# A change to a kernel

A Trainium2 kernel in Tile. Each change is traced through the code before it is run; then its result is given, and at the end why.

## The inputs

From the reference program:

~~~python
kernel_name = 'mk_cond_resid_d2_seqx_r8_66e575'
~~~

The reference program's inputs, by name, type and shape:

~~~text
x: float32 [8, 128, 512]
itok_B_0_15: int32 [8]
itok_Bx16_0_63: int32 [8, 16]
itok_B_207_1644: int32 [8]
L0_cond_weight: float32 [16, 512, 512]
L1_cond_Wq: float32 [4096, 512]
L1_cond_Wk: float32 [1024, 512]
L1_cond_Wv: float32 [1024, 512]
L1_cond_Wo: float32 [512, 4096]
L1_cond_q_norm_w: float32 [128]
L1_cond_k_norm_w: float32 [128]
L1_cond_k_cache: float32 [64, 32, 8, 128]
L1_cond_v_cache: float32 [64, 32, 8, 128]
~~~

## The kernel

This version passes the check below.

~~~python
import math
from contextlib import ExitStack
import numpy as np
import concourse.bass as bass
import concourse.tile as tile
from concourse import mybir
from concourse.masks import make_identity
from concourse._compat import with_exitstack
FP = mybir.dt.float32
I32 = mybir.dt.int32
AF = mybir.ActivationFunctionType
ALU = mybir.AluOpType
AX = mybir.AxisListType
PSUM = bass.MemoryType.PSUM
P = 128
B = 8
S = 128
HID = 512
KC = HID // P
D = 128
HQ, HK = 32, 8
REP = HQ // HK
PAGES, PSIZE, NPP = 64, 32, 16
L = NPP * PSIZE
LC = L // P
LA = L + S
Q4 = P // 4
NC = LA // P
QK = LA // 4
NADAPT = 16
G = 4
GK = HK // G
GQ = HQ // G
THETA = 10000.0
EPS = 1e-6
SCALE = 1.0 / float(np.sqrt(D))
FAR = 1e30
TWO_PI_1 = 6.28125
TWO_PI_2 = math.floor((2 * math.pi - TWO_PI_1) * 2**20) / 2**20
TWO_PI_3 = 2 * math.pi - TWO_PI_1 - TWO_PI_2
ROUND = 1.5 * 2**23
PI_BELOW = 3.1415925
@with_exitstack
def lora_then_paged_attention(
    ctx: ExitStack,
    tc: tile.TileContext,
    x: bass.AP,
    adapter_ids: bass.AP,
    block_table: bass.AP,
    seqlens: bass.AP,
    lora_w: bass.AP,
    wq: bass.AP,
    wk: bass.AP,
    wv: bass.AP,
    wo: bass.AP,
    q_norm_w: bass.AP,
    k_norm_w: bass.AP,
    k_cache: bass.AP,
    v_cache: bass.AP,
    inv_freq: bass.AP,
    out: bass.AP,
):
    nc = tc.nc
    H2 = D // 2
    GW = GK * D
    def pool(name, bufs=1, **kw):
        return ctx.enter_context(tc.tile_pool(name=name, bufs=bufs, **kw))
    const = pool("const")
    wts = pool("wts")
    stage = pool("stage", 3)
    facing = pool("facing", 2)
    lora = pool("lora")
    cache = pool("cache")
    values_p = pool("values", 2)
    news = pool("news", 3)
    work = pool("work")
    probs = pool("probs", 3)
    turned = pool("turned", 2)
    pts = pool("pts")
    small = pool("small", 2)
    xch = pool("xch", 3, space=bass.MemoryType.DRAM)
    ps_sc = pool("ps_sc", 2, space=PSUM)
    ps_mm = pool("ps_mm", 4, space=PSUM)
    ctx.enter_context(tc.manual_schedule())
    ids_i = const.tile([P, B], I32, name="ids_i")
    acc = [const.tile([P, HID], FP, name=f"acc_{b}") for b in range(B)]
    x1T = [const.tile([P, KC, S], FP, name=f"x1T_{b}") for b in range(B)]
    def load_x(b, eng=None):
        (eng or nc.sync).dma_start(out=acc[b], in_=x[b])
    load_x(0, nc.scalar)
    len_i = const.tile([P, B], I32, name="len_i")
    nc.scalar.dma_start(out=len_i, in_=seqlens.partition_broadcast(P))
    ivf = const.tile([P, H2], FP, name="ivf")
    nc.scalar.dma_start(out=ivf, in_=inv_freq.partition_broadcast(P))
    def weight_rows(kind, g, n, m=1):
        if kind == "kv":
            src = wk if n < 2 else wv
            lo = g * GW + (n % 2) * P
            return src[lo : lo + m * P, :]
        if kind in ("q0", "q1"):
            lo = (g * GQ + 4 * int(kind[1])) * D + n * P
            return wq[lo : lo + m * P, :]
        half = int(kind[1])
        lo = (g * GQ + 4 * half) * D
        return wo[n * P : (n + m) * P, lo : lo + 4 * D]
    raw = {}
    first = {}
    for kind, pl, tag in (("kv", turned, "tp"), ("lora", turned, "tp"), ("q0", pts, "pT")):
        t = pl.tile([P, 4, REP, QK], FP, tag=tag, name=f"raw_{kind}")
        first[kind] = t.rearrange("p a r k -> p (a r k)")[:, 0 : 4 * HID]
    t = wts.tile([P, 4, 4, 4, Q4], FP, tag="o1", name="raw_q1")
    first["q1"] = t.rearrange("p n b c j -> p (n b c j)")
    def load_first(kind, n, m, eng):
        eng.dma_start(
            out=first[kind][:, n * 512 : (n + m) * 512].rearrange("p (n i) -> p n i", n=m),
            in_=weight_rows(kind, 0, n, m).rearrange("(n p) i -> p n i", p=P),
        )
        for k in range(n, n + m):
            raw[kind, 0, k] = first[kind][:, k * 512 : (k + 1) * 512]
    lraw = {}
    def load_lora(b, dst):
        n = nc.values_load(
            adapter_ids.unsqueeze(0)[:, b : b + 1],
            engines=[mybir.EngineType.SP],
            min_val=0,
            max_val=NADAPT - 1,
            skip_runtime_bounds_check_because="an adapter's number is below the number of adapters",
        )
        lraw[b] = dst
        nc.sync.dma_start(
            out=dst.rearrange("p (j i) -> p j i", j=4),
            in_=lora_w[bass.ds(n, 1), :, :].rearrange("m (p j) i -> p (m j) i", j=4),
        )
    def lora_tile(b):
        t = lora.tile([P, 4, REP, QK], FP, tag="raw", name=f"lraw_{b}")
        return t.rearrange("p a r k -> p (a r k)")[:, 0 : 4 * HID]
    load_lora(0, first["lora"])
    load_first("kv", 0, 2, nc.sync)
    load_first("kv", 2, 2, nc.scalar)
    load_first("q0", 0, 4, nc.sync)
    load_x(1)
    load_lora(1, lora_tile(1))
    load_first("q1", 0, 4, nc.sync)
    load_x(2)
    for k in range(2):
        for n in range(4):
            t = (acc, x1T)[k][B - 4 + n]
            raw[f"o{k}", 0, n] = t if k == 0 else t.rearrange("p c s -> p (c s)")
            nc.sync.dma_start(out=raw[f"o{k}", 0, n], in_=weight_rows(f"o{k}", 0, n))
    nc.scalar.dma_start(out=ids_i, in_=adapter_ids.partition_broadcast(P))
    bt_i = work.tile([P, 4, S], I32, tag="oT0", name="bt_i")
    bt_i = bt_i.rearrange("p a s -> p (a s)")[:, 0 : 4 * B * LC].rearrange("p (c q) -> p c q", q=4)
    nc.scalar.dma_start(
        out=bt_i.rearrange("p c q -> p (c q)"),
        in_=block_table.rearrange("b n -> (b n)").partition_broadcast(P),
    )
    wn = const.tile([P, 2, D], FP, name="wn")
    par = const.tile([P, 1], I32, name="par")
    nc.gpsimd.iota(par, pattern=[[0, 1]], base=0, channel_multiplier=1)
    ident = const.tile([P, P], FP, name="ident")
    make_identity(nc, ident)
    inner = const.tile([P, 1], FP, name="inner")
    quad = const.tile([P, 1], FP, name="quad")
    for a in range(4):
        rows = slice(Q4 * a, Q4 * a + Q4)
        nc.gpsimd.iota(
            inner[rows, :],
            pattern=[[0, 1]],
            base=0,
            channel_multiplier=1,
            allow_small_or_imprecise_dtypes=True,
        )
        nc.gpsimd.memset(quad[rows, :], float(a))
    key_no = const.tile([P, 4, LC, Q4], FP, name="key_no")
    nc.gpsimd.iota(
        key_no,
        pattern=[[1, 4], [P, LC], [4, Q4]],
        base=0,
        channel_multiplier=0,
        allow_small_or_imprecise_dtypes=True,
    )
    mhalf = const.tile([P, GQ + GK], FP, name="mhalf")
    nc.gpsimd.memset(mhalf, -0.5)
    masks = [const.tile([P, 4, NC, Q4], FP, name=f"mask_{n}") for n in range(2)]
    for m in masks:
        nc.gpsimd.memset(m[:, :, LC, :], 0.0)
    nc.gpsimd.dma_start(out=wn[:, 1, :], in_=k_norm_w.partition_broadcast(P))
    nc.gpsimd.dma_start(out=wn[:, 0, :], in_=q_norm_w.partition_broadcast(P))
    lora_ix = const.tile([P, B], I32, name="lora_ix")
    lora_rows = lora_w.rearrange("m (p j) i -> (m p) (j i)", j=4)
    def gather_lora(b):
        lraw[b] = lora_tile(b)
        nc.gpsimd.indirect_dma_start(
            out=lraw[b],
            out_offset=None,
            in_=lora_rows,
            in_offset=bass.IndirectOffsetOnAxis(ap=lora_ix[:, b : b + 1], axis=0),
        )
    steps = [(g, b) for g in range(G) for b in range(B)]
    last = len(steps) - 1
    TR = 0.11
    turns_at = {}
    def at(i, s, early, f, n=4):
        turns_at.setdefault((i + s // 8, s % 8), []).append((early, n * TR, f))
    for i, (g, b) in enumerate(steps):
        if i == 0:
            at(i, 1, True, lambda: turn_x1(1))
            at(i, 3, False, lambda: turn_q(0, 1))
            at(i, 7, False, lambda: turn_q(1, 0))
            for n, h in enumerate((5, 6, 6, 7)):
                at(i, h, False, lambda n=n: turn_weights(("o0", 0, n)))
            for n, h in enumerate((7, 8, 9, 10)):
                at(i, h, False, lambda n=n: turn_weights(("o1", 0, n)))
        if i == last:
            at(i - 1, 6, False, lambda: turn_q(last, 0))
            at(i, 2, True, lambda: turn_q(last, 1))
        at(i, 2, True, lambda i=i: turn_k(i, 1), 1)
        if i < last:
            at(i, 6 if i else 7, False, lambda i=i: turn_k(i + 1, 0), 1)
        if g == 0 and b + 2 < B:
            at(i, 0, True, lambda b=b: turn_x(b + 2))
            for c in range(KC):
                at(i, c if i else c + 2, False, lambda b=b, c=c: turn_lora(b + 2, c))
            at(i, 8 if i else 9, True, lambda b=b: turn_x1(b + 2))
    for turns in turns_at.values():
        turns.sort(key=lambda t: not t[0])
    turns_of, turn_when, reads_at = [], {}, {}
    def read_at(slot, key):
        reads_at.setdefault(slot, []).append(key)
    for g in range(1, G):
        before = 8 * B * (g - 1)
        for k, kind in enumerate(("kv", "q0", "q1")):
            for n in range(4):
                turn_when[before + 9 + 5 * (4 * k + n) // 2] = len(turns_of)
                turns_of.append((kind, g, n))
                read_at(before + 8 * (B - 2) + (2, 4, 6)[k] + n, (kind, g, n))
        for n, slot in enumerate((39, 42, 45, 62, 64, 66, 68, 70)):
            key = (f"o{n // 4}", g, n % 4)
            turn_when[before + slot] = len(turns_of)
            turns_of.append(key)
            read_at(8 * (B * g + 1) + n - n // 4 * 2, key)
    loaded = [0]
    def load_next(eng=nc.scalar):
        if loaded[0] < len(turns_of):
            key = turns_of[loaded[0]]
            loaded[0] += 1
            t = stage.tile([P, 512], FP, tag="st", name="st_{}_{}_{}".format(*key))
            eng.dma_start(out=t, in_=weight_rows(*key))
            raw[key] = t
    val_ix = const.tile([P, G, B * LC], I32, name="val_ix")
    key_ix = const.tile([P, G, B * LC], I32, name="key_ix")
    rows_of = {}
    def row_parts():
        sel = const.tile([P, 3], FP, name="sel")
        for k in range(3):
            nc.vector.tensor_scalar(sel[:, k : k + 1], inner, 8.0 * (k + 1), None, ALU.is_ge)
        sk = const.tile([P, 1], FP, name="sk")
        nc.vector.scalar_tensor_tensor(
            out=sk, in0=inner, scalar=4.0, in1=quad, op0=ALU.mult, op1=ALU.add
        )
        for k in range(3):
            nc.vector.scalar_tensor_tensor(
                out=sk, in0=sel[:, k : k + 1], scalar=-32.0, in1=sk, op0=ALU.mult, op1=ALU.add
            )
        nc.vector.tensor_scalar(sk, sk, float(G), None, ALU.mult)
        sv = const.tile([P, 1], FP, name="sv")
        nc.vector.tensor_scalar(sv, inner, float(G), None, ALU.mult)
        temp = work.tile([P, 4, S], FP, tag="oT1", name="pages").rearrange("p h d -> p (h d)")
        bt_f = temp[:, 0 : 4 * B * LC].rearrange("p (c q) -> p c q", q=4)
        rows_of.update(sel=sel, sk=sk, sv=sv, bt_f=bt_f)
        for k, name in enumerate(("key", "step", "val")):
            rows_of[name] = temp[:, (4 + k) * B * LC : (5 + k) * B * LC]
    def row_numbers():
        sel, sk, sv, bt_f = (rows_of[n] for n in ("sel", "sk", "sv", "bt_f"))
        key, step, val = (rows_of[n] for n in ("key", "step", "val"))
        nc.vector.tensor_copy(bt_f, bt_i)
        for k in range(3):
            nc.gpsimd.tensor_tensor(step, bt_f[:, :, k + 1], bt_f[:, :, k], ALU.subtract)
            nc.gpsimd.tensor_scalar(step, step, sel[:, k : k + 1], 1.0, ALU.mult, ALU.mult)
            nc.gpsimd.tensor_tensor(key, key if k else bt_f[:, :, 0], step, ALU.add)
        nc.gpsimd.tensor_scalar(key, key, float(PSIZE * G), sk, ALU.mult, ALU.add)
        for r in range(4):
            rows = slice(32 * r, 32 * r + 32)
            nc.gpsimd.tensor_scalar(
                val[rows, :], bt_f[rows, :, r], float(PSIZE * G), sv[rows, :], ALU.mult, ALU.add
            )
    def row_tables(groups):
        for g in groups:
            nc.vector.tensor_scalar(key_ix[:, g, :], rows_of["key"], float(g), None, ALU.add)
            nc.vector.tensor_scalar(val_ix[:, g, :], rows_of["val"], float(g), None, ALU.add)
    CW = const.tile([P, 2, B, D], FP, name="CW")
    SW = const.tile([P, 2, B, D], FP, name="SW")
    len_f = const.tile([P, B], FP, name="len_f")
    rope = {}
    def table_set(func):
        nc.scalar.activation(rope["one"], rope["one"], func)
    rope["one"] = const.tile([P, 1], FP, name="one")
    nc.gpsimd.memset(rope["one"], 0.0)
    def rope_angles():
        nc.vector.tensor_copy(len_f, len_i)
        par_f = const.tile([P, 1], FP, name="par_f")
        nc.vector.tensor_copy(par_f, par)
        pos = const.tile([P, B], FP, name="pos")
        nc.vector.tensor_scalar(pos, len_f, par_f, None, ALU.add)
        def temp(tag):
            t = work.tile([P, 4, D], FP, tag=tag, name=f"rope_{tag}")
            return t.rearrange("p h (u d) -> p (h u) d", u=2)
        ang, turns, sin, cos = temp("q0"), temp("q1"), temp("tq0"), temp("sw")
        nc.vector.tensor_tensor(
            ang,
            pos.unsqueeze(2).to_broadcast([P, B, H2]),
            ivf.unsqueeze(1).to_broadcast([P, B, H2]),
            ALU.mult,
        )
        nc.vector.tensor_scalar(turns, ang, 1.0 / (2 * math.pi), ROUND, ALU.mult, ALU.add)
        nc.vector.tensor_scalar(turns, turns, ROUND, None, ALU.subtract)
        for part in (TWO_PI_1, TWO_PI_2, TWO_PI_3):
            nc.vector.scalar_tensor_tensor(
                out=ang, in0=turns, scalar=-part, in1=ang, op0=ALU.mult, op1=ALU.add
            )
        nc.vector.tensor_scalar(ang, ang, PI_BELOW, -PI_BELOW, ALU.min, ALU.max)
        nc.scalar.activation(sin, ang, AF.Sin)
        nc.scalar.activation(cos, ang, AF.Abs)
        rope["sin"], rope["cos"] = sin, cos
    def rope_cos():
        cos = rope["cos"]
        nc.vector.tensor_scalar(cos, cos, -1.0, math.pi / 2, ALU.mult, ALU.add)
        nc.scalar.activation(cos, cos, AF.Sin)
        table_set(AF.Exp)
    def rope_table(n):
        sin, cos = rope["sin"], rope["cos"]
        if n == 0:
            nc.vector.tensor_scalar(wn[:, 0, :], wn[:, 0, :], -SCALE, None, ALU.mult)
        w1 = wn[:, n, 0:H2].unsqueeze(1).to_broadcast([P, B, H2])
        w2 = wn[:, n, H2:D].unsqueeze(1).to_broadcast([P, B, H2])
        nc.vector.tensor_tensor(SW[:, n, :, H2:D], sin, w1, ALU.mult)
        nc.vector.scalar_tensor_tensor(
            out=SW[:, n, :, 0:H2], in0=sin, scalar=-1.0, in1=w2, op0=ALU.mult, op1=ALU.mult
        )
        nc.vector.tensor_tensor(CW[:, n, :, 0:H2], cos, w1, ALU.mult)
        nc.vector.tensor_tensor(CW[:, n, :, H2:D], cos, w2, ALU.mult)
    pending, later, to_write = [], [], []
    UNIT = 0.86
    def transposed(name, blocks, dsts, copy=None, spare=False):
        if spare:
            t = ps_sc.tile([P, 1024], FP, tag="sc", name=name)[:, 0:HID]
        else:
            t = ps_mm.tile([P, HID], FP, tag="mm", name=name)
        t = t.rearrange("p (c n) -> p c n", c=4)
        for j, blk in enumerate(blocks):
            nc.tensor.transpose(t[:, j, :], blk, ident)
        for dst, lo, n in dsts:
            (copy or nc.scalar.copy)(dst, t[:, lo : lo + n, :])
    def chunks(ap):
        return [ap[:, c * P : (c + 1) * P] for c in range(KC)]
    wT = {}
    def turn_weights(key, copy=nc.scalar.copy):
        kind, a, n = key
        if n == 0:
            wT[kind] = wts.tile([P, 4, 4, 4, Q4], FP, tag=kind, name=f"w_{kind}_{a}")
        t = ps_mm.tile([P, HID], FP, tag="mm", name="wt_{}_{}_{}".format(*key))
        rows = raw.pop(key)
        for c in range(KC):
            nc.tensor.transpose(t[:, c * P : (c + 1) * P], rows[:, c * P : (c + 1) * P], ident)
        copy(
            wT[kind][:, n, :, :, :].rearrange("p b c j -> p c b j"),
            t.rearrange("p (c b j) -> p c b j", c=4, b=4),
        )
    def weights_of(kind, c):
        return wT[kind].rearrange("p n b c j -> p (n b) c j")[:, :, c, :]
    w_dram = {}
    def send_weights(kind, a, n):
        t = facing.tile([P, 4, 4, Q4], FP, tag="tw", name=f"tw_{kind}_{a}_{n}")
        nc.vector.transpose(t, raw.pop((kind, a, n)).rearrange("p (c i a) -> p a c i", c=4, a=4))
        if n == 0:
            w_dram[kind, a] = xch.tile([4, 4, P, 4 * Q4], FP, tag=f"xw_{kind}", name=f"xw_{kind}_{a}")
        return lambda: nc.scalar.dma_start(
            out=w_dram[kind, a][n].rearrange("b (i a) x -> (b i) (a x)", a=4),
            in_=t.rearrange("p a c j -> p (a c j)"),
        )
    def receive_weights(kind, a, n):
        if n == 0:
            wT[kind] = wts.tile([P, 4, 4, 4, Q4], FP, tag=kind, name=f"w_{kind}_{a}")
        nc.scalar.dma_start(
            out=wT[kind][:, n, :, :, :].rearrange("p b c j -> p b (c j)"),
            in_=w_dram[kind, a][n].rearrange("b p x -> p b x"),
        )
    def turn_lora(b, c, copy=None, spare=False):
        if c == 0:
            wT["lora"] = lora.tile([P, KC, 4, P], FP, tag="wT", name=f"wT_{b}")
        rows = lraw[b].rearrange("p (j i) -> p j i", j=4)
        transposed(
            f"lw_{b}_{c}",
            [rows[:, j, c * P : (c + 1) * P] for j in range(4)],
            [(wT["lora"][:, c, :, :], 0, 4)],
            copy,
            spare,
        )
    def turn_x(b, copy=None):
        transposed(f"x_{b}", chunks(acc[b]), [(x1T[b], 0, 4)], copy)
    def turn_x1(b, copy=None):
        transposed(f"x1_{b}", chunks(acc[b]), [(x1T[b], 0, 4)], copy)
    def group(name, pieces, after, width=HID):
        y = [None]
        def piece(k, operands):
            if k == 0:
                if len(pending) > 1:
                    run(pending)
                y[0] = ps_mm.tile([P, HID], FP, tag="mm", name=name)[:, 0:width]
            lhsT, rhs = operands()
            nc.tensor.matmul(y[0], lhsT=lhsT, rhs=rhs, start=(k == 0), stop=(k == len(pieces) - 1))
            if k == len(pieces) - 1:
                after(y[0])
        return [(UNIT, lambda k=k, o=o: piece(k, o)) for k, o in enumerate(pieces)]
    def add_to_acc(b, store=False, half=None):
        cols = slice(0, HID) if half is None else slice(256 * half, 256 * half + 256)
        def after(y):
            def add():
                nc.vector.tensor_tensor(acc[b][:, cols], y, acc[b][:, cols], ALU.add)
                if store:
                    (nc.scalar if half else nc.sync).dma_start(
                        out=out[b][:, cols], in_=acc[b][:, cols]
                    )
            pending.append(add)
        return after
    def lora_y(b):
        def after(y):
            def add():
                a = acc[b].rearrange("s (p j) -> s j p", j=4)
                nc.vector.tensor_tensor(a, y.rearrange("s (j p) -> s j p", j=4), a, ALU.add)
            pending.append(add)
        return group(
            f"y_{b}",
            [
                lambda c=c: (x1T[b][:, c, :], wT["lora"][:, c, :, :].rearrange("k j p -> k (j p)"))
                for c in range(KC)
            ],
            after,
        )
    k_rows = k_cache.rearrange("n s (g h) d -> (n s g) (h d)", g=G)
    v_rows = v_cache.rearrange("n s (g h) d -> (n s g) (h d)", g=G)
    class Step:
        def __init__(self):
            self.kT, self.qT, self.q, self.pT, self.oT = {}, {}, {}, {}, {}
            self.scaled = set()
    st = [Step() for _ in steps]
    def gather(i, dst, src, rows, c):
        g, b = steps[i]
        at = b * LC + c
        nc.gpsimd.indirect_dma_start(
            out=dst[:, c, :],
            out_offset=None,
            in_=src,
            in_offset=bass.IndirectOffsetOnAxis(ap=rows[:, g, at : at + 1], axis=0),
        )
    def gather_k(i, c):
        s = st[i]
        if c == 0:
            s.kc = cache.tile([P, LC, GW], FP, tag="kc", name=f"kc_{i}")
        gather(i, s.kc, k_rows, key_ix, c)
    def gather_v(i, c):
        s = st[i]
        if c == 0:
            s.vc = values_p.tile([P, LC, GW], FP, tag="vc", name=f"vc_{i}")
        gather(i, s.vc, v_rows, val_ix, c)
    def make_mask(i):
        b = steps[i][1]
        nc.vector.tensor_scalar(
            masks[i % 2][:, :, 0:LC, :], key_no, len_f[:, b : b + 1], FAR, ALU.is_ge, ALU.mult
        )
    by_pe = {(0, 0), (0, 1), (1, 0), (last, 0), (last, 1)}
    def rotate(i, y, dst, ss, table, n, between=None):
        b = steps[i][1]
        heads = GK if table else 4
        t = y[:, 0 : heads * D].rearrange("p (h d) -> p h d", d=D)
        sq = work.tile([P, D], FP, tag="sq", name=f"sq_{i}_{table}")
        for h in range(heads):
            nc.scalar.activation(
                sq, t[:, h, :], AF.Square, scale=float(D) ** -0.5, accum_out=ss[:, h : h + 1]
            )
        sw = work.tile([P, 4, D], FP, tag="sw", name=f"sw_{i}_{table}")
        turned_order = i > 0 and (table == 1 or (i, n) in by_pe)
        cw = dst
        if turned_order and table:
            cw = sw[:, 2 : 2 + heads, :]
        elif turned_order:
            cw = work.tile([P, 4, D], FP, tag=f"tq{n}", name=f"cw_{i}_{n}")
        nc.vector.tensor_tensor(
            cw, t, CW[:, table, b, :].unsqueeze(1).to_broadcast([P, heads, D]), ALU.mult
        )
        for lo, hi in ((0, H2), (H2, 0)):
            nc.vector.tensor_tensor(
                sw[:, 0:heads, lo : lo + H2],
                t[:, :, hi : hi + H2],
                SW[:, table, b, lo : lo + H2].unsqueeze(1).to_broadcast([P, heads, H2]),
                ALU.mult,
            )
        if between:
            between()
        if turned_order:
            nc.gpsimd.tensor_tensor(
                dst.rearrange("p h (i a) -> p h a i", a=4),
                cw.rearrange("p h (a i) -> p h a i", a=4),
                sw[:, 0:heads, :].rearrange("p h (a i) -> p h a i", a=4),
                ALU.add,
            )
        else:
            nc.gpsimd.tensor_tensor(dst, cw, sw[:, 0:heads, :], ALU.add)
    def norm_scales(i, n, width):
        s = st[i]
        ss = s.ss[n]
        rs = small.tile([P, 6], FP, tag=f"rs{n}", name=f"rs_{i}_{n}")
        nc.gpsimd.tensor_scalar(ss[:, 0:width], ss[:, 0:width], EPS, 1.0, ALU.add, ALU.mult)
        nc.gpsimd.tensor_tensor(rs[:, 0:width], ss[:, 0:width], mhalf[:, 0:width], ALU.pow)
        def rest():
            for h in range(4):
                q = s.q[n][:, h, :]
                nc.scalar.activation(q, q, AF.Identity, scale=rs[:, h : h + 1])
            if n == 0:
                for j in range(GK):
                    nc.vector.tensor_scalar(
                        s.k[:, j, :], s.k[:, j, :], rs[:, 4 + j : 5 + j], None, ALU.mult
                    )
            s.scaled.add(n)
            if (i, n) not in by_pe:
                later.append(lambda: send_q(i, n))
        pending.append(rest)
    def project(i, what):
        g, b = steps[i]
        s = st[i]
        def after_kv(y):
            s.k = work.tile([P, GK, D], FP, tag="k", name=f"k_{i}")
            s.vn = news.tile([P, GW], FP, tag="vn", name=f"vn_{i}")
            s.ss = [
                small.tile([P, 6], FP, tag=f"ss{n}", name=f"ss_{i}_{n}") for n in range(2)
            ]
            def rest():
                nc.scalar.copy(s.vn, y[:, GW : 2 * GW])
                rotate(i, y, s.k, s.ss[0][:, 4:6], 1, 0)
            pending.append(rest)
        def after_q(n):
            def after(y):
                s.q[n] = work.tile([P, 4, D], FP, tag=f"q{n}", name=f"q_{i}_{n}")
                def rest():
                    rotate(
                        i,
                        y,
                        s.q[n],
                        s.ss[n][:, 0:4],
                        0,
                        n,
                        lambda: norm_scales(i, n, 6 if n == 0 else 4),
                    )
                pending.append(rest)
            return after
        after = after_kv if what == "kv" else after_q(int(what[1]))
        return group(
            f"pj_{i}_{what}",
            [lambda c=c: (x1T[b][:, c, :], weights_of(what, c)) for c in range(KC)],
            after,
        )
    def turn_kc(i, j, copy=None):
        s = st[i]
        s.kT[j] = work.tile([P, 4, NC, Q4], FP, tag=f"kT{j}", name=f"kT_{i}_{j}")
        t = ps_mm.tile([P, HID], FP, tag="mm", name=f"kct_{i}_{j}")
        t = t.rearrange("d (c a i) -> d c a i", c=LC, a=4)
        for c in range(LC):
            nc.tensor.transpose(
                t[:, c, :, :].rearrange("d a i -> d (a i)"), s.kc[:, c, j * D : (j + 1) * D], ident
            )
        (copy or nc.scalar.copy)(s.kT[j][:, :, 0:LC, :].rearrange("d a c i -> d c a i"), t)
    def turn_k(i, j, copy=None):
        s = st[i]
        t = ps_mm.tile([P, HID], FP, tag="mm", name=f"kt_{i}_{j}")
        t = t[:, 0:P].rearrange("d (i a) -> d i a", a=4)
        nc.tensor.transpose(t.rearrange("d i a -> d (i a)"), s.k[:, j, :], ident)
        (copy or nc.scalar.copy)(s.kT[j][:, :, LC, :].rearrange("d a i -> d i a"), t)
    def turn_q(i, n, copy=None):
        s = st[i]
        assert n in s.scaled
        s.qT[n] = work.tile([P, 4, 4, Q4], FP, tag=f"qT{n}", name=f"qT_{i}_{n}")
        t = ps_mm.tile([P, HID], FP, tag="mm", name=f"qt_{i}_{n}")
        for h in range(4):
            nc.tensor.transpose(t[:, h * S : (h + 1) * S], s.q[n][:, h, :], ident)
        (copy or nc.scalar.copy)(
            s.qT[n].rearrange("d b h q -> d h b q"), t.rearrange("d (h b q) -> d h b q", h=4, b=4)
        )
    to_read = []
    def send_k(i):
        s = st[i]
        tk = work.tile([P, 4, GK, LC * Q4], FP, tag="tk", name=f"tk_{i}")
        for j in range(GK):
            nc.vector.transpose(
                tk[:, :, j, :].rearrange("p a (c k) -> p a c k", c=LC),
                s.kc[:, :, j * D : (j + 1) * D].rearrange("p c (a d) -> p a c d", a=4),
            )
        s.xk = xch.tile([4, P, GK, LC * Q4], FP, tag="xk", name=f"xk_{i}")
        nc.sync.dma_start(
            out=s.xk.rearrange("b (i a) h x -> (b i) (a h x)", a=4),
            in_=tk.rearrange("p a h x -> p (a h x)"),
        )
    def receive_k(i, j):
        s = st[i]
        s.kT[j] = work.tile([P, 4, NC, Q4], FP, tag=f"kT{j}", name=f"kT_{i}_{j}")
        nc.sync.dma_start(
            out=s.kT[j][:, :, 0:LC, :].rearrange("d b c k -> d b (c k)"),
            in_=s.xk[:, :, j, :].rearrange("b d x -> d b x"),
        )
    def send_q(i, n):
        s = st[i]
        tq = work.tile([P, 4, 4, Q4], FP, tag=f"tq{n}", name=f"tq_{i}_{n}")
        nc.vector.transpose(tq, s.q[n].rearrange("p h (a d) -> p a h d", a=4))
        xq = xch.tile([4, P, 4, Q4], FP, tag=f"xq{n}", name=f"xq_{i}_{n}")
        nc.sync.dma_start(
            out=xq.rearrange("b (i a) h q -> (b i) (a h q)", a=4),
            in_=tq.rearrange("p a h q -> p (a h q)"),
        )
        def receive():
            s.qT[n] = work.tile([P, 4, 4, Q4], FP, tag=f"qT{n}", name=f"qT_{i}_{n}")
            nc.sync.dma_start(
                out=s.qT[n].rearrange("d b h q -> d b (h q)"),
                in_=xq.rearrange("b d h q -> d b (h q)"),
            )
        to_read.append((now[0], 0, receive))
    now = [0]
    def values(i, j, at_once=False):
        s = st[i]
        def operands(c):
            pT = s.pT[j].rearrange("p b r (c q) -> p c (b r) q", c=NC)
            v = s.vc[:, c, :] if c < LC else s.vn
            return v[:, j * D : (j + 1) * D], pT[:, c, :, :]
        def after(o):
            s.oT[j] = work.tile([P, REP, S], FP, tag=f"oT{j}", name=f"oT_{i}_{j}")
            def copy():
                nc.scalar.copy(s.oT[j].rearrange("p h s -> p (h s)"), o)
            if at_once:
                copy()
            else:
                pending.append(copy)
        return group(f"o_{i}_{j}", [lambda c=c: operands(c) for c in range(NC)], after)
    def output(i, half=None):
        g, b = steps[i]
        s = st[i]
        cols = slice(0, 16) if half is None else slice(8 * half, 8 * half + 8)
        return group(
            f"out_{i}",
            [
                lambda h=h: (s.oT[h // 4][:, h % 4, :], weights_of(f"o{h // 4}", h % 4)[:, cols, :])
                for h in range(GQ)
            ],
            add_to_acc(b, g == G - 1, half),
            HID if half is None else HID // 2,
        )
    class Unit:
        pass
    def turn_p(u, r):
        if r == 0:
            u.tp = turned.tile([P, 4, REP, QK], FP, tag="tp", name=f"tp_{u.i}_{u.j}")
        nc.vector.transpose(u.tp[:, :, r, :], u.p.pop(r).rearrange("q (a k) -> q a k", a=4))
    def turn_p_pe(u, r):
        if r == 0:
            u.pT = turned.tile([P, 4, REP, QK], FP, tag="tp", name=f"pT_{u.i}_{u.j}")
            st[u.i].pT[u.j] = u.pT
        t = ps_sc.tile([P, 1024], FP, tag="sc", name=f"pt_{u.i}_{r}")
        p = u.p.pop(r)
        for c in range(NC):
            nc.tensor.transpose(t[:, c * P : (c + 1) * P], p[:, c * P : (c + 1) * P], ident)
        nc.scalar.copy(
            u.pT[:, :, r, :].rearrange("p b (c q) -> p c b q", c=NC),
            t[:, 0:LA].rearrange("p (c b q) -> p c b q", c=NC, b=4),
        )
    def send(u):
        u.scr = xch.tile([4, P, REP * QK], FP, tag="xp", name=f"xp_{u.i}_{u.j}")
        nc.sync.dma_start(
            out=u.scr.rearrange("b (i a) x -> (b i) (a x)", a=4),
            in_=u.tp.rearrange("p a r k -> p (a r k)"),
        )
    def receive(u):
        pl, tag = (lora, "raw") if u.j and u.i >= B - 3 else (pts, "pT")
        pT = pl.tile([P, 4, REP, QK], FP, tag=tag, name=f"pT_{u.i}_{u.j}")
        nc.sync.dma_start(
            out=pT.rearrange("p b r k -> p b (r k)"), in_=u.scr.rearrange("b p x -> p b x")
        )
        st[u.i].pT[u.j] = pT
    def run(queue):
        calls = list(queue)
        queue.clear()
        for f in calls:
            f()
    both = [0]
    def either(dst, src):
        both[0] += 1
        if both[0] % 2:
            nc.scalar.copy(dst, src)
        else:
            nc.vector.tensor_copy(dst, src)
    def flush(pieces=()):
        for _, f in pieces:
            f()
        while pending:
            run(pending)
    on_act, on_vec = nc.scalar.copy, nc.vector.tensor_copy
    row_parts()
    table_set(AF.Sin)
    turn_x(0, on_act)
    for c in range(KC):
        turn_lora(0, c, on_act)
    for n in range(2):
        turn_weights(("kv", 0, n), on_act)
    row_numbers()
    rope_angles()
    row_tables((0,))
    for c in range(LC):
        gather_k(0, c)
    for c in range(LC):
        gather_v(0, c)
    rope_cos()
    for _, f in lora_y(0):
        f()
    for n in range(2, 4):
        turn_weights(("kv", 0, n), on_act)
    for n in range(4):
        turn_weights(("q0", 0, n), on_act)
    flush()
    turn_x1(0, on_vec)
    rope_table(1)
    rope_table(0)
    for n in range(2):
        turn_weights(("q1", 0, n), on_act)
    for what in ("kv", "q0"):
        for _, f in project(0, what):
            f()
        run(pending)
    for n in range(2, 4):
        turn_weights(("q1", 0, n), on_act)
    turn_x(1, on_act)
    for c in range(KC):
        turn_lora(1, c, on_act if c < 2 else on_vec, True)
    for j in range(GK):
        turn_kc(0, j, on_vec)
    run(pending)
    row_tables(range(1, G))
    nc.vector.scalar_tensor_tensor(
        out=lora_ix,
        in0=ids_i,
        scalar=float(HID // 4),
        in1=par.to_broadcast([P, B]),
        op0=ALU.mult,
        op1=ALU.add,
    )
    for c in range(LC):
        gather_k(1, c)
    gather_lora(2)
    for _, f in lora_y(1):
        f()
    for _ in range(3):
        load_next()
    turn_q(0, 0, on_act)
    turn_k(0, 0, on_act)
    run(pending)
    make_mask(0)
    prev = None
    for i, (g, b) in enumerate(steps):
        s = st[i]
        main = []
        if i == 0:
            main += project(0, "q1")
        early = i >= B - 2
        if i and not early:
            main += values(i - 1, 0)
        if i < last:
            main += project(i + 1, "kv") + project(i + 1, "q0")
        if early:
            main += values(i - 1, 0)
        if i == last:
            main += output(i - 2)
        if g == 0 and b + 2 < B and i:
            main += lora_y(b + 2)
        if i and not early:
            main += values(i - 1, 1)
        if i < last:
            main += project(i + 1, "q1")
        if early and i < last:
            main += values(i - 1, 1)
        if i == 0:
            main += lora_y(2)
        if i == last:
            pieces = output(i - 1)
            main += pieces[:3] + values(i - 1, 1, True) + pieces[3:]
        elif i and i != last - 1:
            main += output(i - 1)
        unit = None
        for h in range(8):
            j, r = h // 4, h % 4
            if r == 0:
                unit = Unit()
                unit.i, unit.j, unit.p = i, j, {}
                unit.mn, unit.sm, unit.rc = (
                    small.tile([P, REP], FP, tag=t, name=f"{t}_{i}_{j}") for t in ("mn", "sm", "rc")
                )
            sc = ps_sc.tile([P, 1024], FP, tag="sc", name=f"sc_{i}_{h}")
            for lo, hi in ((0, L), (L, LA)):
                nc.tensor.matmul(
                    sc[:, lo:hi],
                    lhsT=s.qT[j][:, r, :, :].rearrange("d h q -> d (h q)"),
                    rhs=s.kT[j].rearrange("d a c i -> d (a c i)")[:, lo:hi],
                    start=True,
                    stop=True,
                )
            p = probs.tile([P, LA], FP, tag="p", name=f"p_{i}_{h}")
            unit.p[r] = p
            one = slice(r, r + 1)
            nc.vector.tensor_tensor_reduce(
                out=p,
                in0=sc[:, 0:LA],
                in1=masks[i % 2].rearrange("p a c i -> p (a c i)"),
                scale=1.0,
                scalar=3.0e38,
                op0=ALU.add,
                op1=ALU.min,
                accum_out=unit.mn[:, one],
            )
            now[0] = 8 * i + h
            run(pending)
            turns = turns_at.pop((i, h), [])
            for early, _, f in turns:
                if early:
                    f()
            nc.scalar.activation(
                p, p, AF.Exp, bias=unit.mn[:, one], scale=-1.0, accum_out=unit.sm[:, one]
            )
            if prev is not None:
                u, pr = prev
                if u.i < last or u.j == 0:
                    turn_p(u, pr)
                if pr == REP - 1:
                    send(u)
                    to_read.append((8 * i + h, 1, lambda u=u: receive(u)))
            run(later)
            run(to_write)
            if 8 * i + h in turn_when:
                to_write.append(send_weights(*turns_of[turn_when[8 * i + h]]))
            for key in reads_at.get(8 * i + h, []):
                receive_weights(*key)
            due = [r for r in to_read if r[0] < 8 * i + h]
            to_read[:] = [r for r in to_read if r[0] == 8 * i + h]
            for _, _, f in sorted(due, key=lambda r: r[1]):
                f()
            if h == 0 and i:
                receive_k(i, 1)
            if h == (1 if i else 3) and i < last:
                send_k(i + 1)
            if h == 4 and i < last:
                receive_k(i + 1, 0)
            ahead = sum(c for k in range(h + 1, 8) for _, c, _ in turns_at.get((i, k), []))
            mine = sum(t[1] for t in turns)
            share = (sum(c for c, _ in main) + ahead + mine) / (8 - h) - mine
            took = 0.0
            while main and (h == 7 or took + main[0][0] / 2 <= share):
                cost, f = main.pop(0)
                f()
                took += cost
            for early, _, f in turns:
                if not early:
                    f()
            if i == last and h > 4:
                turn_p_pe(*prev)
            nc.vector.reciprocal(unit.rc[:, one], unit.sm[:, one])
            q = p
            if i == last and j == 1:
                unit.p[r] = probs.tile([P, LA], FP, tag="p", name=f"pk_{h}")
                p = p.rearrange("q (a c i) -> q a c i", a=4, c=NC)
                q = unit.p[r].rearrange("q (c i a) -> q a c i", a=4, c=NC)
            nc.gpsimd.tensor_scalar(q, p, unit.rc[:, one], 1.0, ALU.mult, ALU.mult)
            prev = (unit, r)
            if i < last:
                if i + 1 < last and h in ((3, 5) if i else (4, 5)):
                    c = 0 if h < 5 else 2
                    gather_k(i + 2, c)
                    gather_k(i + 2, c + 1)
                for c in {6: (0, 1), 7: (2, 3)}.get(h, ()) if i else (range(LC) if h == 7 else ()):
                    gather_v(i + 1, c)
                if h == 6:
                    pending.append(lambda i=i: make_mask(i + 1))
            if g == 0 and h == 6 and b + 3 < B:
                load_x(b + 3)
                gather_lora(b + 3)
            if 8 * i + h - 1 in turn_when:
                load_next()
    run(pending)
    halves = [output(last, half) for half in range(2)]
    both = halves[0][0:4] + halves[1][0:4]
    for part in (values(last, 0), both, values(last, 1), halves[0][4:], halves[1][4:]):
        for _, f in part:
            f()
        run(pending)
        if prev is not None:
            turn_p_pe(*prev)
            prev = None
_INS = [
    "x",
    "itok_B_0_15",
    "itok_Bx16_0_63",
    "itok_B_207_1644",
    "L0_cond_weight",
    "L1_cond_Wq",
    "L1_cond_Wk",
    "L1_cond_Wv",
    "L1_cond_Wo",
    "L1_cond_q_norm_w",
    "L1_cond_k_norm_w",
    "L1_cond_k_cache",
    "L1_cond_v_cache",
]
_OUT = ((B, S, HID), "float32")
def _inv_freq():
    e = np.arange(0, D, 2, dtype=np.float32) / np.float32(D)
    power = np.power(THETA, e.astype(np.float64)).astype(np.float32)
    return np.float32(1.0) / power
def kernel(**inputs):
    import concourse.bacc as bacc
    from concourse.bass_utils import run_bass_kernel_spmd
    nc = bacc.Bacc("TRN2", target_bir_lowering=False, num_devices=1)
    arrays = {f"in_{name}_dram": np.ascontiguousarray(inputs[name]) for name in _INS}
    arrays["in_inv_freq_dram"] = _inv_freq()
    args = [
        nc.dram_tensor(name, a.shape, mybir.dt.from_np(a.dtype), kind="ExternalInput").ap()
        for name, a in arrays.items()
    ]
    shape, dtype = _OUT
    args.append(
        nc.dram_tensor("out_0_dram", shape, mybir.dt.from_np(np.dtype(dtype)), kind="ExternalOutput").ap()
    )
    with tile.TileContext(nc) as tc:
        lora_then_paged_attention(tc, *args)
    r = run_bass_kernel_spmd(nc, [arrays], core_ids=[0])
    return r.results[0]["out_0_dram"]
~~~

## The check

Each version is built for the chip and then run in the instruction-level simulator with its race detector on. The run must end, and the outputs must be finite and agree with the reference within bounds. A version can fail by a data race, a semaphore race, a deadlock, NaN or inf, wrong values, a read of memory that it has not written, or a refusal by the build. The simulator fills memory that was never written with NaN and refuses most reads of bytes that still belong to an earlier tile. Tile gives a tile its slot at its first write; tiles of one tag take their slots in the order in which the code first writes them, while other ready work may be reordered; a deadlock over slots is found when the kernel is built.

## Change 1, to the kernel above

~~~diff
--- before.py
+++ after.py
@@ -88,10 +88,6 @@
     def load_x(b, eng=None):
         (eng or nc.sync).dma_start(out=acc[b], in_=x[b])
     load_x(0, nc.scalar)
-    len_i = const.tile([P, B], I32, name="len_i")
-    nc.scalar.dma_start(out=len_i, in_=seqlens.partition_broadcast(P))
-    ivf = const.tile([P, H2], FP, name="ivf")
-    nc.scalar.dma_start(out=ivf, in_=inv_freq.partition_broadcast(P))
     def weight_rows(kind, g, n, m=1):
         if kind == "kv":
             src = wk if n < 2 else wv
@@ -118,7 +114,7 @@
         for k in range(n, n + m):
             raw[kind, 0, k] = first[kind][:, k * 512 : (k + 1) * 512]
     lraw = {}
-    def load_lora(b, dst):
+    def load_lora(b, dst, parts=1):
         n = nc.values_load(
             adapter_ids.unsqueeze(0)[:, b : b + 1],
             engines=[mybir.EngineType.SP],
@@ -127,38 +123,46 @@
             skip_runtime_bounds_check_because="an adapter's number is below the number of adapters",
         )
         lraw[b] = dst
-        nc.sync.dma_start(
-            out=dst.rearrange("p (j i) -> p j i", j=4),
-            in_=lora_w[bass.ds(n, 1), :, :].rearrange("m (p j) i -> p (m j) i", j=4),
-        )
+        for k in range(parts):
+            js = slice(4 * k // parts, 4 * (k + 1) // parts)
+            nc.sync.dma_start(
+                out=dst.rearrange("p (j i) -> p j i", j=4)[:, js, :],
+                in_=lora_w[bass.ds(n, 1), :, :].rearrange("m (p j) i -> p (m j) i", j=4)[:, js, :],
+            )
     def lora_tile(b):
         t = lora.tile([P, 4, REP, QK], FP, tag="raw", name=f"lraw_{b}")
         return t.rearrange("p a r k -> p (a r k)")[:, 0 : 4 * HID]
-    load_lora(0, first["lora"])
+    load_first("kv", 2, 2, nc.scalar)
+    load_lora(0, first["lora"], 2)
     load_first("kv", 0, 2, nc.sync)
-    load_first("kv", 2, 2, nc.scalar)
     load_first("q0", 0, 4, nc.sync)
+    for n in (0, 2):
+        load_first("q1", n, 2, nc.sync)
     load_x(1)
     load_lora(1, lora_tile(1))
-    load_first("q1", 0, 4, nc.sync)
     load_x(2)
     for k in range(2):
         for n in range(4):
             t = (acc, x1T)[k][B - 4 + n]
             raw[f"o{k}", 0, n] = t if k == 0 else t.rearrange("p c s -> p (c s)")
             nc.sync.dma_start(out=raw[f"o{k}", 0, n], in_=weight_rows(f"o{k}", 0, n))
-    nc.scalar.dma_start(out=ids_i, in_=adapter_ids.partition_broadcast(P))
+    ident = const.tile([P, P], FP, name="ident")
+    make_identity(nc, ident)
     bt_i = work.tile([P, 4, S], I32, tag="oT0", name="bt_i")
     bt_i = bt_i.rearrange("p a s -> p (a s)")[:, 0 : 4 * B * LC].rearrange("p (c q) -> p c q", q=4)
-    nc.scalar.dma_start(
+    nc.gpsimd.dma_start(
         out=bt_i.rearrange("p c q -> p (c q)"),
         in_=block_table.rearrange("b n -> (b n)").partition_broadcast(P),
     )
+    len_i = const.tile([P, B], I32, name="len_i")
+    nc.gpsimd.dma_start(out=len_i, in_=seqlens.partition_broadcast(P))
+    ivf = const.tile([P, H2], FP, name="ivf")
+    nc.gpsimd.dma_start(out=ivf, in_=inv_freq.partition_broadcast(P))
     wn = const.tile([P, 2, D], FP, name="wn")
+    nc.gpsimd.dma_start(out=wn[:, 1, :], in_=k_norm_w.partition_broadcast(P))
+    nc.gpsimd.dma_start(out=wn[:, 0, :], in_=q_norm_w.partition_broadcast(P))
     par = const.tile([P, 1], I32, name="par")
     nc.gpsimd.iota(par, pattern=[[0, 1]], base=0, channel_multiplier=1)
-    ident = const.tile([P, P], FP, name="ident")
-    make_identity(nc, ident)
     inner = const.tile([P, 1], FP, name="inner")
     quad = const.tile([P, 1], FP, name="quad")
     for a in range(4):
@@ -184,8 +188,6 @@
     masks = [const.tile([P, 4, NC, Q4], FP, name=f"mask_{n}") for n in range(2)]
     for m in masks:
         nc.gpsimd.memset(m[:, :, LC, :], 0.0)
-    nc.gpsimd.dma_start(out=wn[:, 1, :], in_=k_norm_w.partition_broadcast(P))
-    nc.gpsimd.dma_start(out=wn[:, 0, :], in_=q_norm_w.partition_broadcast(P))
     lora_ix = const.tile([P, B], I32, name="lora_ix")
     lora_rows = lora_w.rearrange("m (p j) i -> (m p) (j i)", j=4)
     def gather_lora(b):
@@ -204,8 +206,8 @@
         turns_at.setdefault((i + s // 8, s % 8), []).append((early, n * TR, f))
     for i, (g, b) in enumerate(steps):
         if i == 0:
-            at(i, 1, True, lambda: turn_x1(1))
-            at(i, 3, False, lambda: turn_q(0, 1))
+            at(i, 2, True, lambda: turn_x1(1))
+            at(i, 2, False, lambda: turn_q(0, 1))
             at(i, 7, False, lambda: turn_q(1, 0))
             for n, h in enumerate((5, 6, 6, 7)):
                 at(i, h, False, lambda n=n: turn_weights(("o0", 0, n)))
@@ -238,7 +240,7 @@
             key = (f"o{n // 4}", g, n % 4)
             turn_when[before + slot] = len(turns_of)
             turns_of.append(key)
-            read_at(8 * (B * g + 1) + n - n // 4 * 2, key)
+            read_at(8 * (B * g + 1) + n - n // 4 * 3, key)
     loaded = [0]
     def load_next(eng=nc.scalar):
         if loaded[0] < len(turns_of):
@@ -356,7 +358,7 @@
     wT = {}
     def turn_weights(key, copy=nc.scalar.copy):
         kind, a, n = key
-        if n == 0:
+        if kind not in wT:
             wT[kind] = wts.tile([P, 4, 4, 4, Q4], FP, tag=kind, name=f"w_{kind}_{a}")
         t = ps_mm.tile([P, HID], FP, tag="mm", name="wt_{}_{}_{}".format(*key))
         rows = raw.pop(key)
@@ -396,6 +398,11 @@
             copy,
             spare,
         )
+    def turn_lora_row(b, j, copy):
+        if j == 0:
+            wT["lora"] = lora.tile([P, KC, 4, P], FP, tag="wT", name=f"wT_{b}")
+        rows = lraw[b].rearrange("p (j i) -> p j i", j=4)
+        transposed(f"lw_{b}_{j}", chunks(rows[:, j, :]), [(wT["lora"][:, :, j, :], 0, 4)], copy)
     def turn_x(b, copy=None):
         transposed(f"x_{b}", chunks(acc[b]), [(x1T[b], 0, 4)], copy)
     def turn_x1(b, copy=None):
@@ -505,7 +512,8 @@
                 ALU.add,
             )
         else:
-            nc.gpsimd.tensor_tensor(dst, cw, sw[:, 0:heads, :], ALU.add)
+            add = nc.gpsimd if i or table else nc.vector
+            add.tensor_tensor(dst, cw, sw[:, 0:heads, :], ALU.add)
     def norm_scales(i, n, width):
         s = st[i]
         ss = s.ss[n]
@@ -703,42 +711,53 @@
     row_parts()
     table_set(AF.Sin)
     turn_x(0, on_act)
-    for c in range(KC):
-        turn_lora(0, c, on_act)
+    turn_weights(("kv", 0, 2), on_act)
+    turn_weights(("kv", 0, 3), on_vec)
+    for j in range(4):
+        turn_lora_row(0, j, (on_act, on_vec)[j % 2])
     for n in range(2):
         turn_weights(("kv", 0, n), on_act)
+    nc.scalar.dma_start(out=ids_i, in_=adapter_ids.partition_broadcast(P))
     row_numbers()
-    rope_angles()
     row_tables((0,))
     for c in range(LC):
         gather_k(0, c)
+    rope_angles()
+    for _, f in lora_y(0):
+        f()
+    for n in range(2):
+        turn_weights(("q0", 0, n), on_act)
+    flush()
+    rope_cos()
+    for n in range(2, 4):
+        turn_weights(("q0", 0, n), on_act)
+    turn_x1(0, on_vec)
+    for n in range(2):
+        turn_weights(("q1", 0, n), on_act)
+    rope_table(1)
+    for _, f in project(0, "kv"):
+        f()
+    run(pending)
+    rope_table(0)
+    for _, f in project(0, "q0"):
+        f()
+    run(pending)
+    for j in range(GK):
+        turn_kc(0, j, on_vec)
+    for n in range(2, 4):
+        turn_weights(("q1", 0, n), on_act)
+    run(pending)
     for c in range(LC):
         gather_v(0, c)
-    rope_cos()
-    for _, f in lora_y(0):
+    for _, f in project(0, "q1"):
         f()
-    for n in range(2, 4):
-        turn_weights(("kv", 0, n), on_act)
-    for n in range(4):
-        turn_weights(("q0", 0, n), on_act)
-    flush()
-    turn_x1(0, on_vec)
-    rope_table(1)
-    rope_table(0)
-    for n in range(2):
-        turn_weights(("q1", 0, n), on_act)
-    for what in ("kv", "q0"):
-        for _, f in project(0, what):
-            f()
-        run(pending)
-    for n in range(2, 4):
-        turn_weights(("q1", 0, n), on_act)
-    turn_x(1, on_act)
+    turn_x(1, on_vec)
     for c in range(KC):
-        turn_lora(1, c, on_act if c < 2 else on_vec, True)
-    for j in range(GK):
-        turn_kc(0, j, on_vec)
-    run(pending)
+        turn_lora(1, c, on_vec if c % 2 else on_act, True)
+    turn_q(0, 0, on_act)
+    turn_k(0, 0, on_act)
+    for c in range(LC):
+        gather_k(1, c)
     row_tables(range(1, G))
     nc.vector.scalar_tensor_tensor(
         out=lora_ix,
@@ -748,15 +767,9 @@
         op0=ALU.mult,
         op1=ALU.add,
     )
-    for c in range(LC):
-        gather_k(1, c)
     gather_lora(2)
-    for _, f in lora_y(1):
-        f()
     for _ in range(3):
         load_next()
-    turn_q(0, 0, on_act)
-    turn_k(0, 0, on_act)
     run(pending)
     make_mask(0)
     prev = None
@@ -764,7 +777,7 @@
         s = st[i]
         main = []
         if i == 0:
-            main += project(0, "q1")
+            main += lora_y(1)
         early = i >= B - 2
         if i and not early:
             main += values(i - 1, 0)
~~~

### Trace

1. The diff in order.
 - `len_i` and `ivf` loads move from the scalar queue to the gpsimd queue, after `bt_i`.
 - `load_lora` gains `parts`; adapter 0 loads in two halves.
 - The startup loads are reordered, and raw q1 loads as two pairs.
 - `ids_i` is loaded later; `ident` is built earlier; `bt_i` and `wn` use the gpsimd queue.
 - `turn_x1(1)` moves from h=1 to h=2, and `turn_q(0, 1)` from 3 to 2.
 - The `o1` weight reads come up to one slot sooner (`n // 4 * 3`).
 - `turn_weights` allocates when `kind not in wT`; `turn_lora_row` is new.
 - The final add of `rotate` for q of step 0 moves to Vector.
 - The prelude is reordered: `rope_table(0)` follows `project(0, "kv")`; q1 is projected there; `lora_y(1)` moves into step 0's `main`.

2. Loads. For `parts=2`, `js` is 0:2 and then 2:4, so all four j are written. q1 with `n` in (0, 2) and m=2 sets raw keys 0..3. `ids_i` is written before `lora_ix` reads it. `len_i` and `ivf` are declared and loaded before `rope_angles`. The broadcasts have 128 destination partitions and no cast, which is legal on that queue. These close.

3. `turn_weights` with a new condition. The kv order is 2, 3, 0, 1. The first call allocates `wT["kv"]` and the others fill the remaining n. This function serves only a=0; later groups enter through `receive_weights`, which allocates at n==0. For o0 and o1 in group 0 the first call is n=0. Closed.

4. `turn_lora_row(0, j)`. Is the layout that of `turn_lora`? The old form writes `[:, c, :, :]` from the blocks (j, c). The new one transposes `rows[:, j, c*128:...]` into `t[:, c, :]` and copies it to `wT[:, :, j, :]`, so element (c, j) is the same block. Shapes are [128, 4, 128] on both sides. Closed.

5. `add = nc.gpsimd if i or table else nc.vector`. The operands `dst`, `cw` and `sw` are SBUF fp32, legal on Vector. For i=0, `cw` is `dst`, an elementwise add in place with equal indices. Closed.

6. `read_at` for o1. At n=4 the offset is 4-3=1 and at n=7 it is 4; o0 takes 0..3. Is `w_dram` sent first? The last send is at `before + 70`, and the read for n=7 is at `before + 64 + 8 + 4 = before + 76`. `output(i - 1)` of the previous group's last step is at the end of step 8g, before slot 8(Bg+1). Closed.

7. Is `scaled` set in time? q0: the first `run(pending)` rotates and queues the rest; the next `run(pending)`, after `turn_kc`, adds 0, ahead of `turn_q(0, 0)`. q1: the `run(pending)` before `make_mask(0)` rotates, and h=0 adds 1, ahead of h=2. Closed.

8. Rope scratch. `rope_angles` takes `temp("q0"), temp("q1"), temp("tq0"), temp("sw")` from `work`, a pool with bufs=1. `rope["cos"]` is therefore the tile of tag `sw`, the tag's only slot. The new order is:
 `rope_table(1)`; `project(0, "kv")`; `run(pending)`; `rope_table(0)`.
 The `run(pending)` calls `rotate(0, y, s.k, ..., 1, 0)`, which creates `sw = work.tile(..., tag="sw")` and writes it with `nc.vector.tensor_tensor(sw[:, 0:heads, ...])`. That first write needs the slot of `cos`. The last readers of `cos` are the two `CW[:, 0, ...]` products of `rope_table(0)`, later in the code and also on Vector. A tile's slot is released only after all its accessors. Before the change both tables preceded every rotation.

9. Can the later readers go ahead of the blocked write? They depend only on sin, cos and `wn`, so a scheduler free to reorder could issue them. The kernel, however, enters `tc.manual_schedule()`, which by its name keeps the written order; its code is left out. In the written order Vector has the `sw` write waiting for a release behind two Vector instructions that come after it: a cycle within one queue. The tag has no second slot to break it. `sin` in `tq0` has no such successor before `rope_table(0)`, and s.q[0] in tag `q0` follows the last use of `ang`.

10. Step 0's `main`, in case the build goes through: 4 pieces of `lora_y(1)`, then 4 of kv of step 1, q0, q1 and `lora_y(2)`, 20 pieces or 17.2. The later turns sum to 5.5 and h=0's own to 0.44. At h=0 the share is 23.14/8 - 0.44 = 2.45, so three pieces go (1.72 + 0.43 = 2.15 fits, 3.01 does not). At h=1 the share is (14.62 + 5.5)/7 = 2.87, again three pieces: the last of `lora_y(1)` and kv pieces c=0, 1. These read `x1T[1]`, which still holds `turn_x(1)`'s transpose of x; the LoRA add runs from `pending` at h=2 and `turn_x1(1)` follows it. Two of four contraction chunks of step 1's k and v thus lack the adapter's contribution: finite, wrong numbers. No semaphore helps, since the code order itself is wrong.

11. `turn_lora(2, 0)` at the end of h=2 replaces `wT["lora"]`; `lora_y(1)` has finished at h=1. The `lora` raw slot: `gather_lora(2)` follows the four `turn_lora(1, c)`. `kc`: `gather_k(1)` follows `turn_kc(0, j)`. All close.

12. Two faults stand. The slot cycle over tag `sw` would be met at the build, given that the manual schedule keeps Vector's order. The stale `x1T[1]` would show as wrong values only if the scheduler hoists `rope_table(0)`. A deadlock is forecast first, wrong values being the alternative.

Verdict before the run: it deadlocks (chance of passing: 3 in 100).

### Result

The version deadlocked.

~~~text
DeadlockException: Deadlock detected!
Tile sw_0_1_382 (needed by I-384, InstTensorTensor from kernel.py::499) is waiting for a slot of tag 'sw' of pool 'work' (bufs=1); all of that tag's slots are held by rope_sw_302.
Tile wt_q1_0_2_425 (needed by I-426, InstMatmult from kernel.py::366) is waiting for a slot of tag 'mm' of pool 'ps_mm' (bufs=4); all of that tag's slots are held by kct_0_0_412, kct_0_1_419, pj_0_kv_369, pj_0_q0_392.
If the tiles on a line above must be live at the same time, raise bufs= for their tag or give some of them another tag.
  line 947, in kernel: with tile.TileContext(nc) as tc:
~~~

## Trying a fix

Step 8 found it: sw_0_1_382, the kv rotation's scratch, awaits rope_sw_302, the cosines that rope_table(0) still reads. The second line's full mm follows from that stalled Vector. A repair needs another slot for cos; step 10's early kv pieces need turn_x1(1) before them.

~~~diff
--- before.py
+++ after.py
@@ -207,5 +207,4 @@
     for i, (g, b) in enumerate(steps):
         if i == 0:
-            at(i, 2, True, lambda: turn_x1(1))
             at(i, 2, False, lambda: turn_q(0, 1))
             at(i, 7, False, lambda: turn_q(1, 0))
@@ -308,5 +307,5 @@
             t = work.tile([P, 4, D], FP, tag=tag, name=f"rope_{tag}")
             return t.rearrange("p h (u d) -> p (h u) d", u=2)
-        ang, turns, sin, cos = temp("q0"), temp("q1"), temp("tq0"), temp("sw")
+        ang, turns, sin, cos = temp("q0"), temp("q1"), temp("tq0"), temp("tq1")
         nc.vector.tensor_tensor(
             ang,
@@ -778,5 +777,5 @@
         main = []
         if i == 0:
-            main += lora_y(1)
+            main += lora_y(1) + [(4 * TR, lambda: (run(pending), turn_x1(1)))]
         early = i >= B - 2
         if i and not early:
~~~

Tag tq1 already has 512 floats per partition and is next written by send_q(1, 1), after both tables, so no space is added. The main queue now orders the adapter's add and turn_x1(1) before kv whatever the pacing. Recounted, lora_y(2) starts at h=6, after turn_lora(2, 3) at h=5, and q0 of step 1 is scaled by h=6. The reordered loads remain the risk; a pass is expected. Chance of passing: 84 in 100.

The patched version passed the check.

The pass confirms that the cosines' slot in `sw` was what stopped the build, and that the patched order gives right values; the patched version was not run on a chip. The patch cures the fault for the check. Neither repair was tested alone, so the stale `x1T[1]` rests on the count. It gives up `turn_x1(1)`'s fixed place at h=2. Writing `rope_table(0)` before `run(pending)` would mend the slot cycle too, so a repair does not need another slot for `cos`.

## Why change 1 failed

A one-buffer tag passes to its next tile only after the last use of the old one. Here that use and the next first write are both Vector instructions whose written order was kept, so the use has to be written first. This comes from the message and from `bufs=1`. In the first kernel, both rope tables stood before any `project(0, ...)`.

For the second fault, which no run showed, the rule is that an operand has to be refreshed before a paced piece reads it. In the first kernel, `project(0, "q1")` led `main`, and `turn_x1(1)` came at h=1 before the kv pieces.

On a chip. The build stops while the instructions are being ordered, so no program exists and nothing reaches a chip.

The trace in hindsight. Steps 8 and 9 decided it. Step 9 rested on the name of `manual_schedule()`, whose code is left out; the message bears out that Vector's order was kept. The jammed `mm` tag was not foreseen, but it is a consequence.

Step 10's second fault recounts correctly: 20 pieces, 17.2, shares 2.45 and 2.87, three pieces each. The build stopped before it could show. The patched version lacks it, because `run(pending)` and `turn_x1(1)` now stand in `main` between `lora_y(1)` and the kv pieces.

To carry over. When code is reordered under a manual schedule, list each tag that scratch tiles share with later work, and check that no use that frees a slot stands behind the first write that waits for that slot, in the same engine's order or through a chain of waits. When pieces move into a paced list, count which slot each falls in against the refresh of its operand.
